# A change to a kernel

A Trainium2 kernel in raw Bass. Each change is traced through the code before it is run; then its result is given, and at the end why.

## The inputs

From the reference program:

~~~python
kernel_name = 'mk_dlrm_tower_d1_rec_r8_e07e4a'
~~~

The reference program's inputs, by name, type and shape:

~~~text
dense_ctx: float32 [512, 16]
ids: int32 [512, 27]
tbl_0: float32 [1250, 128]
tbl_1: float32 [12500, 128]
tbl_2: float32 [1250, 128]
tbl_3: float32 [1250, 128]
tbl_4: float32 [1000, 128]
tbl_5: float32 [1000, 128]
tbl_6: float32 [1000, 128]
tbl_7: float32 [12500, 128]
tbl_8: float32 [12500, 128]
tbl_9: float32 [125000, 128]
tbl_10: float32 [1000, 128]
tbl_11: float32 [1250, 128]
tbl_12: float32 [12500, 128]
tbl_13: float32 [12500, 128]
tbl_14: float32 [1000, 128]
tbl_15: float32 [1250, 128]
tbl_16: float32 [12500, 128]
tbl_17: float32 [1250, 128]
tbl_18: float32 [1000, 128]
tbl_19: float32 [1250, 128]
tbl_20: float32 [12500, 128]
tbl_21: float32 [12500, 128]
tbl_22: float32 [1000, 128]
tbl_23: float32 [1000, 128]
tbl_24: float32 [1000, 128]
tbl_25: float32 [1250, 128]
tbl_26: float32 [1250, 128]
W_top1: float32 [367, 512]
b_top1: float32 [512]
W_top2: float32 [512, 256]
b_top2: float32 [256]
W_top3: float32 [256, 1]
~~~

## The kernel

This version passes the check below.

~~~python
import numpy as np
import concourse.bass as bass
from concourse import mybir
from contextlib import ExitStack
B = 512
F = 27
D = 128
ND = 16
H1, H2 = 512, 256
P = 128
T = B // P
SLOT = 32
GS = P // SLOT
GROUPS = P // GS
UNIT = 8
UNITS = GROUPS // UNIT
Q = P // SLOT
K1 = 7
BANK = 512
ROWS_OH = 1000
CH = 8
CR = ROWS_OH // CH
ONEHOT = [4, 5, 6, 10, 14, 18]
X = len(ONEHOT)
NT = 4
GATHERED = [f for f in range(F) if f not in ONEHOT]
NGF = len(GATHERED)
ORDER = ONEHOT + GATHERED
TG = [(a, min(a + 4, NGF)) for a in range(0, NGF, 4)]
NTG = len(TG)
MC = H1 // P
MC2 = H2 // P
def tower(nc, ids, ids_t, dense_t, tbls, w1, w2, cols, y):
    fp32 = mybir.dt.float32
    i32 = mybir.dt.int32
    ALU = mybir.AluOpType
    ACT = mybir.ActivationFunctionType
    with ExitStack() as ctx:
        def sb(name, shape, dt=fp32):
            return ctx.enter_context(nc.sbuf_tensor(name, shape, dt))
        def pb(name, shape):
            return ctx.enter_context(nc.psum_tensor(name, shape, fp32))
        def sem(name):
            return ctx.enter_context(nc.semaphore(name))
        ids_sb = sb("ids_sb", [P, T, F], i32)
        ids_bc = sb("ids_bc", [CR, X, B], i32)
        tbl_sb = sb("tbl_sb", [CR, NT, CH * D])
        onehot = sb("onehot", [CR, 2, CH, B])
        row_i = sb("row_i", [P, CH], i32)
        row_no = sb("row_no", [P, CH])
        emb = sb("emb", [P, T, NGF, D])
        embT = sb("embT", [P, T, P, SLOT])
        ident = sb("ident", [P, P])
        dots = sb("dots", [P, T, K1, P])
        w1_sb = sb("w1_sb", [P, K1, H1])
        w2_sb = sb("w2_sb", [P, MC, H2])
        cols_sb = sb("cols_sb", [P, MC + 2 * MC2])
        b1_sb = cols_sb[:, 0:MC]
        b2_sb = cols_sb[:, MC:MC + MC2]
        w3_sb = cols_sb[:, MC + MC2:MC + 2 * MC2]
        h1 = sb("h1", [P, MC, P])
        h2 = sb("h2", [P, MC2, P])
        y_sb = sb("y_sb", [1, B])
        tp = pb("tp", [P, 2, BANK])
        gram = [pb(f"gram{i}", [P, 2, BANK]) for i in range(2)]
        half = [pb(f"half{i}", [P, 4, P]) for i in range(2)]
        s_ids = sem("s_ids")
        s_idsbc = sem("s_idsbc")
        s_tbl = [sem(f"s_tbl{n}") for n in range(X)]
        s_w1 = sem("s_w1")
        s_wr = sem("s_wr")
        s_dense = sem("s_dense")
        s_rowi = sem("s_rowi")
        s_row = sem("s_row")
        s_id0 = sem("s_id0")
        s_ident = sem("s_ident")
        s_zero = sem("s_zero")
        s_oh = sem("s_oh")
        s_gat = [[sem(f"s_gat{t}_{g}") for g in range(NTG)] for t in range(T)]
        s_tp = sem("s_tp")
        s_tpfree = sem("s_tpfree")
        s_embA = sem("s_embA")
        s_gram = sem("s_gram")
        s_dotsa = sem("s_dotsa")
        s_dotsv = sem("s_dotsv")
        s_ps1 = sem("s_ps1")
        s_h1a = sem("s_h1a")
        s_h1v = sem("s_h1v")
        s_ps2 = sem("s_ps2")
        s_h2a = sem("s_h2a")
        s_h2v = sem("s_h2v")
        s_ps3 = sem("s_ps3")
        s_y = sem("s_y")
        s_out = sem("s_out")
        block = ctx.enter_context(nc.Block())
        fills = []
        for n in range(X):
            fills.append(("oh", n))
            if n == 2:
                fills += [("tp", 0, g) for g in range(NTG)]
        for t in range(1, T):
            fills += [("tp", t, g) for g in range(NTG)]
        fill_no = {w: i for i, w in enumerate(fills)}
        @block.sync
        def _(sp):
            sp.dma_start(ids_sb[:], ids.rearrange("(t p) f -> p t f", p=P)).then_inc(s_ids, 16)
            for n, f in enumerate(ONEHOT):
                sp.dma_start(ids_bc[:, n, :], ids_t[f:f + 1, :].broadcast_to([CR, B])).then_inc(s_idsbc, 16)
            for n, f in enumerate(ONEHOT):
                if n >= NT:
                    sp.wait_ge(s_tp, fill_no[("oh", n - NT)] + 1)
                sp.dma_start(tbl_sb[:, n % NT, :], tbls[f].rearrange("(p c) d -> p (c d)", c=CH)).then_inc(s_tbl[n], 16)
            sp.wait_ge(s_y, T)
            sp.dma_start(y, y_sb[:, :]).then_inc(s_out, 16)
            sp.wait_ge(s_out, 16)
        @block.gpsimd
        def _(pool):
            nc.gpsimd.iota(row_i[:], pattern=[[1, CH]], base=0, channel_multiplier=CH).then_inc(s_rowi, 1)
            nc.gpsimd.memset(ident[:], 0.0).then_inc(s_id0, 1)
            pool.wait_ge(s_id0, 1)
            nc.gpsimd.affine_select(out=ident[:], in_=ident[:], compare_op=ALU.not_equal, fill=1.0, base=0,
                                    pattern=[[-1, P]], channel_multiplier=1).then_inc(s_ident, 1)
            pool.wait_ge(s_ids, 16)
            for t in range(T):
                for g, (a, e) in enumerate(TG):
                    for n in range(a, e):
                        f = GATHERED[n]
                        nc.gpsimd.indirect_dma_start(
                            out=emb[:, t, n, :], out_offset=None, in_=tbls[f],
                            in_offset=bass.IndirectOffsetOnAxis(ap=ids_sb[:, t, f:f + 1], axis=0),
                        ).then_inc(s_gat[t][g], 16)
        def evac_fill(eng, copy, what):
            i = fill_no[what]
            eng.wait_ge(s_tp, i + 1)
            if what[0] == "oh":
                n = what[1]
                copy(embT[:, :, :, n].rearrange("p t b -> p (t b)"), tp[:, i % 2, :]).then_inc(s_tpfree if i % 2 == 0 else s_embA, 1)
            else:
                _, t, g = what
                a, e = TG[g]
                copy(embT[:, t, :, X + a:X + e],
                     tp[:, i % 2, 0:(e - a) * P].rearrange("p (f b) -> p b f", f=e - a)).then_inc(
                         s_tpfree if i % 2 == 0 else s_embA, 1)
        def evac_unit(eng, copy, t, u, samples, final):
            i = t * UNITS + u
            eng.wait_ge(s_gram, i + 1)
            for s in samples:
                for q in range(Q):
                    nk = min(K1, F - 1 - K1 * q)
                    src = gram[i % 2][SLOT * s:SLOT * s + F, :, 0:4 * GS * F].rearrange(
                        "p h (g s j) -> p h g s j", g=4, s=GS)[:, :, :, s, K1 * q:K1 * q + nk]
                    dst = dots[SLOT * q:SLOT * q + F, t, 0:nk, :].rearrange(
                        "p k (u h g s) -> p u h g s k", u=UNITS, h=2, g=4)[:, u, :, :, s, :]
                    last = copy(dst, src)
            last.then_inc(final, 1)
        @block.vector
        def _(dve):
            nc.vector.memset(dots[:], 0.0).then_inc(s_zero, 1)
            nc.vector.memset(embT[:, :, :, F:SLOT].rearrange("p t b s -> p (t b) s"), 0.0).then_inc(s_zero, 1)
            dve.wait_ge(s_rowi, 1)
            nc.vector.tensor_copy(row_no[:], row_i[:]).then_inc(s_row, 1)
            dve.wait_ge(s_row, 1)
            dve.wait_ge(s_zero, 2)
            dve.wait_ge(s_idsbc, 16 * X)
            def make_onehot(n):
                if n >= 2:
                    dve.wait_ge(s_tp, fill_no[("oh", n - 2)] + 1)
                for c in range(CH):
                    nc.vector.tensor_scalar(onehot[:, n % 2, c, :], ids_bc[:, n, :], row_no[0:CR, c:c + 1], None,
                                            ALU.is_equal).then_inc(s_oh, 1)
            made = 0
            for i, what in enumerate(fills):
                if what[0] == "oh":
                    while made < min(X, what[1] + 2):
                        make_onehot(made)
                        made += 1
                elif what[1] > 0:
                    break
                if i % 2 == 0:
                    evac_fill(dve, nc.vector.tensor_copy, what)
            for t in range(T):
                if t > 0:
                    for g in range(NTG):
                        if fill_no[("tp", t, g)] % 2 == 0:
                            evac_fill(dve, nc.vector.tensor_copy, ("tp", t, g))
                for u in range(UNITS):
                    evac_unit(dve, nc.vector.tensor_copy, t, u, (2, 3), s_dotsv)
                dve.wait_ge(s_ps1, t * 2 + 2)
                for m in (2, 3):
                    nc.vector.tensor_scalar(h1[:, m, :], half[1][:, m - 2, :], b1_sb[:, m:m + 1], 0.0, ALU.add,
                                            ALU.max).then_inc(s_h1v, 1)
                dve.wait_ge(s_ps2, t * MC2 + 2)
                nc.vector.tensor_scalar(h2[:, 1, :], half[1][:, 2, :], b2_sb[:, 1:2], 0.0, ALU.add,
                                        ALU.max).then_inc(s_h2v, 1)
                dve.wait_ge(s_ps3, t + 1)
                nc.vector.tensor_copy(y_sb[:, t * P:(t + 1) * P], half[0][0:1, 3, :]).then_inc(s_y, 1)
        @block.scalar
        def _(act):
            act.dma_start(w1_sb[:], w1).then_inc(s_w1, 16)
            act.dma_start(w2_sb[:], w2.rearrange("(c p) n -> p c n", p=P)).then_inc(s_wr, 16)
            act.dma_start(cols_sb[:], cols).then_inc(s_wr, 16)
            act.wait_ge(s_zero, 2)
            act.dma_start(dots[3 * SLOT:3 * SLOT + ND, :, K1 - 1, :],
                          dense_t.rearrange("n (t b) -> n t b", t=T)).then_inc(s_dense, 16)
            for i, what in enumerate(fills):
                if what[0] == "tp" and what[1] > 0:
                    break
                if i % 2 == 1:
                    evac_fill(act, nc.scalar.copy, what)
            act.wait_ge(s_wr, 32)
            for t in range(T):
                if t > 0:
                    for g in range(NTG):
                        if fill_no[("tp", t, g)] % 2 == 1:
                            evac_fill(act, nc.scalar.copy, ("tp", t, g))
                for u in range(UNITS):
                    evac_unit(act, nc.scalar.copy, t, u, (0, 1), s_dotsa)
                act.wait_ge(s_ps1, t * 2 + 1)
                for m in (0, 1):
                    nc.scalar.activation(h1[:, m, :], half[0][:, m, :], ACT.Relu, bias=b1_sb[:, m:m + 1]).then_inc(s_h1a, 1)
                act.wait_ge(s_ps2, t * MC2 + 1)
                nc.scalar.activation(h2[:, 0, :], half[0][:, 2, :], ACT.Relu, bias=b2_sb[:, 0:1]).then_inc(s_h2a, 1)
        @block.tensor
        def _(pe):
            def tp_free(i):
                if i >= 2:
                    pe.wait_ge(s_tpfree if i % 2 == 0 else s_embA, i // 2)
            def one_hot(n):
                i = fill_no[("oh", n)]
                tp_free(i)
                pe.wait_ge(s_tbl[n], 16)
                for c in range(CH):
                    pe.wait_ge(s_oh, n * CH + c + 1)
                    last = nc.tensor.matmul(tp[:, i % 2, :], tbl_sb[:, n % NT, c * D:(c + 1) * D], onehot[:, n % 2, c, :],
                                            start=(c == 0), stop=(c == CH - 1))
                last.then_inc(s_tp, 1)
            def transposes(t, g):
                i = fill_no[("tp", t, g)]
                tp_free(i)
                a, e = TG[g]
                pe.wait_ge(s_gat[t][g], 16 * (e - a))
                for n in range(a, e):
                    last = nc.tensor.transpose(tp[:, i % 2, (n - a) * P:(n - a + 1) * P], emb[:, t, n, :], ident[:])
                last.then_inc(s_tp, 1)
            pe.wait_ge(s_ident, 1)
            for what in fills:
                if what[0] == "oh":
                    one_hot(what[1])
                elif what[1] == 0:
                    transposes(0, what[2])
            for t in range(T):
                if t > 0:
                    for g in range(NTG):
                        transposes(t, g)
                n_even = (fill_no[("tp", t, NTG - 1)] + 2) // 2
                n_odd = (fill_no[("tp", t, NTG - 1)] + 1) // 2
                if t == 0:
                    n_even = (fill_no[("oh", X - 1)] + 2) // 2
                    n_odd = (fill_no[("oh", X - 1)] + 1) // 2
                    pe.wait_ge(s_zero, 2)
                pe.wait_ge(s_tpfree, n_even)
                pe.wait_ge(s_embA, n_odd)
                for u in range(UNITS):
                    i = t * UNITS + u
                    if i >= 2:
                        pe.wait_ge(s_dotsa, i - 1)
                        pe.wait_ge(s_dotsv, i - 1)
                    for g in range(UNIT):
                        b0 = (u * UNIT + g) * GS
                        last = nc.tensor.matmul(gram[i % 2][:, g // 4, (g % 4) * GS * F:(g % 4 + 1) * GS * F],
                                                embT[:, t, b0:b0 + GS, :].rearrange("p b s -> p (b s)"),
                                                embT[:, t, b0:b0 + GS, 0:F],
                                                start=True, stop=True)
                    last.then_inc(s_gram, 1)
                if t == 0:
                    pe.wait_ge(s_w1, 16)
                    pe.wait_ge(s_wr, 32)
                    pe.wait_ge(s_dense, 16)
                pe.wait_ge(s_dotsa, UNITS * (t + 1))
                pe.wait_ge(s_dotsv, UNITS * (t + 1))
                if t > 0:
                    pe.wait_ge(s_y, t)
                for m in range(MC):
                    for k in range(K1):
                        last = nc.tensor.matmul(half[m // 2][:, m % 2, :], w1_sb[:, k, m * P:(m + 1) * P], dots[:, t, k, :],
                                                start=(k == 0), stop=(k == K1 - 1))
                    if m % 2 == 1:
                        last.then_inc(s_ps1, 1)
                for m2 in range(MC2):
                    for m in range(MC):
                        pe.wait_ge(s_h1a if m < 2 else s_h1v, 2 * t + 2)
                        last = nc.tensor.matmul(half[m2][:, 2, :], w2_sb[:, m, m2 * P:(m2 + 1) * P],
                                                h1[:, m, :], start=(m == 0), stop=(m == MC - 1))
                    last.then_inc(s_ps2, 1)
                for m2 in range(MC2):
                    pe.wait_ge(s_h2a if m2 == 0 else s_h2v, t + 1)
                    last = nc.tensor.matmul(half[0][0:1, 3, :], w3_sb[:, m2:m2 + 1], h2[:, m2, :],
                                            start=(m2 == 0), stop=(m2 == MC2 - 1))
                last.then_inc(s_ps3, 1)
def kernel(**inputs):
    import concourse.bacc as bacc
    from concourse.bass_utils import run_bass_kernel_spmd as run
    nc = bacc.Bacc("TRN2", target_bir_lowering=False, num_devices=1)
    arrays = {}
    def give(name, a):
        a = np.ascontiguousarray(a)
        arrays[name] = a
        return nc.dram_tensor(name, a.shape, mybir.dt.from_np(a.dtype), kind="ExternalInput").ap()
    w_top1 = np.asarray(inputs["W_top1"])
    w1 = np.zeros((P, K1, H1), w_top1.dtype)
    for j in range(F - 1):
        for i in range(j + 1, F):
            hi, lo = max(ORDER[i], ORDER[j]), min(ORDER[i], ORDER[j])
            w1[SLOT * (j // K1) + i, j % K1] = w_top1[hi * (hi - 1) // 2 + lo]
    w1[3 * SLOT:3 * SLOT + ND, K1 - 1] = w_top1[F * (F - 1) // 2:]
    ids = give("ids_dram", inputs["ids"])
    ids_t = give("ids_t_dram", np.asarray(inputs["ids"]).T)
    dense_t = give("dense_t_dram", np.asarray(inputs["dense_ctx"]).T)
    tbls = [give(f"tbl_{f}_dram", inputs[f"tbl_{f}"]) for f in range(F)]
    w1 = give("w1_dram", w1)
    w2 = give("w2_dram", inputs["W_top2"])
    columns = [np.asarray(inputs[n]).reshape(-1, P) for n in ("b_top1", "b_top2", "W_top3")]
    cols = give("cols_dram", np.concatenate(columns).T)
    y = nc.dram_tensor("y_dram", (B, 1), mybir.dt.float32, kind="ExternalOutput").ap()
    tower(nc, ids, ids_t, dense_t, tbls, w1, w2, cols, y.rearrange("b o -> o b"))
    r = run(nc, [arrays], core_ids=[0])
    return r.results[0]["y_dram"]
~~~

## The check

Each version is built for the chip and then run in the instruction-level simulator with its race detector on. The run must end, and the outputs must be finite and agree with the reference within bounds. A version can fail by a data race, a semaphore race, a deadlock, NaN or inf, wrong values, a read of memory that it has not written, or a refusal by the build. The simulator fills memory that was never written with NaN and refuses most reads of bytes that still belong to an earlier tile.

## Change 1, to the kernel above

~~~diff
--- before.py
+++ after.py
@@ -14,9 +14,13 @@
 GROUPS = P // GS
 UNIT = 8
 UNITS = GROUPS // UNIT
+US = UNIT * GS
 Q = P // SLOT
-K1 = 7
 BANK = 512
+HALF = (F - 1) // 2
+MERGED = HALF + 1
+K1 = -(-MERGED // Q)
+DENSE_Q, DENSE_K = Q - 1, MERGED - K1 * (Q - 1)
 ROWS_OH = 1000
 CH = 8
 CR = ROWS_OH // CH
@@ -24,17 +28,29 @@
 X = len(ONEHOT)
 NT = 4
 GATHERED = [f for f in range(F) if f not in ONEHOT]
-NGF = len(GATHERED)
+NG = len(GATHERED)
 ORDER = ONEHOT + GATHERED
-TG = [(a, min(a + 4, NGF)) for a in range(0, NGF, 4)]
+TRANS = 4
+TG = [(a, min(a + TRANS, NG)) for a in range(0, NG, TRANS)]
 NTG = len(TG)
 MC = H1 // P
 MC2 = H2 // P
-def tower(nc, ids, ids_t, dense_t, tbls, w1, w2, cols, y):
-    fp32 = mybir.dt.float32
-    i32 = mybir.dt.int32
+def fill_order():
+    early = [("tr", t, g) for t in (0, 1) for g in range(NTG)]
+    order = []
+    for n in range(X):
+        order.append(("oh", n))
+        if n >= 2:
+            order += early[:3]
+            early = early[3:]
+    return order + early + [("tr", t, g) for t in range(2, T) for g in range(NTG)]
+def tower(nc, ids, ids_t, dense_t, tbls, w1, w2, cols, pick, y):
+    fp32, bf16, i32, u16 = (mybir.dt.float32, mybir.dt.bfloat16, mybir.dt.int32, mybir.dt.uint16)
     ALU = mybir.AluOpType
     ACT = mybir.ActivationFunctionType
+    FILLS = fill_order()
+    FILL_NO = {w: i for i, w in enumerate(FILLS)}
+    EARLY = [w for w in FILLS if w[0] == "oh" or w[1] < 2]
     with ExitStack() as ctx:
         def sb(name, shape, dt=fp32):
             return ctx.enter_context(nc.sbuf_tensor(name, shape, dt))
@@ -44,83 +60,89 @@
             return ctx.enter_context(nc.semaphore(name))
         ids_sb = sb("ids_sb", [P, T, F], i32)
         ids_bc = sb("ids_bc", [CR, X, B], i32)
-        tbl_sb = sb("tbl_sb", [CR, NT, CH * D])
+        table = sb("table", [CR, NT, CH * D])
         onehot = sb("onehot", [CR, 2, CH, B])
-        row_i = sb("row_i", [P, CH], i32)
+        row_int = sb("row_int", [P, CH], i32)
         row_no = sb("row_no", [P, CH])
-        emb = sb("emb", [P, T, NGF, D])
+        emb = sb("emb", [P, T, NG, D])
         embT = sb("embT", [P, T, P, SLOT])
-        ident = sb("ident", [P, P])
-        dots = sb("dots", [P, T, K1, P])
+        ident = sb("ident", [P, P], bf16)
+        dots = sb("dots", [P, T, 2, K1, P])
+        pick_sb = sb("pick_sb", [P, K1], i32)
         w1_sb = sb("w1_sb", [P, K1, H1])
         w2_sb = sb("w2_sb", [P, MC, H2])
         cols_sb = sb("cols_sb", [P, MC + 2 * MC2])
         b1_sb = cols_sb[:, 0:MC]
         b2_sb = cols_sb[:, MC:MC + MC2]
         w3_sb = cols_sb[:, MC + MC2:MC + 2 * MC2]
-        h1 = sb("h1", [P, MC, P])
-        h2 = sb("h2", [P, MC2, P])
+        h1 = sb("h1", [P, MC, 2 * P])
+        h2 = sb("h2", [P, MC2, 2 * P])
         y_sb = sb("y_sb", [1, B])
-        tp = pb("tp", [P, 2, BANK])
-        gram = [pb(f"gram{i}", [P, 2, BANK]) for i in range(2)]
-        half = [pb(f"half{i}", [P, 4, P]) for i in range(2)]
-        s_ids = sem("s_ids")
-        s_idsbc = sem("s_idsbc")
-        s_tbl = [sem(f"s_tbl{n}") for n in range(X)]
-        s_w1 = sem("s_w1")
-        s_wr = sem("s_wr")
-        s_dense = sem("s_dense")
-        s_rowi = sem("s_rowi")
-        s_row = sem("s_row")
-        s_id0 = sem("s_id0")
-        s_ident = sem("s_ident")
-        s_zero = sem("s_zero")
-        s_oh = sem("s_oh")
-        s_gat = [[sem(f"s_gat{t}_{g}") for g in range(NTG)] for t in range(T)]
-        s_tp = sem("s_tp")
-        s_tpfree = sem("s_tpfree")
-        s_embA = sem("s_embA")
-        s_gram = sem("s_gram")
-        s_dotsa = sem("s_dotsa")
-        s_dotsv = sem("s_dotsv")
-        s_ps1 = sem("s_ps1")
-        s_h1a = sem("s_h1a")
-        s_h1v = sem("s_h1v")
-        s_ps2 = sem("s_ps2")
-        s_h2a = sem("s_h2a")
-        s_h2v = sem("s_h2v")
-        s_ps3 = sem("s_ps3")
-        s_y = sem("s_y")
-        s_out = sem("s_out")
+        fill = pb("fill", [P, 2, BANK])
+        gram = [pb(f"gram{i}", [P, UNIT, P]) for i in range(2)]
+        layer = [pb(f"layer{i}", [P, BANK]) for i in range(2)]
+        emb_h = emb[:].bitcast(bf16).rearrange("p t n (d h) -> p t n h d", h=2)
+        fill_h = fill[:].bitcast(bf16).rearrange("p i (n h b) -> p i n h b", h=2, b=P)
+        fill_u = fill[:].bitcast(u16).rearrange("p i (n h b) -> p i b n h", h=2, b=P)
+        embT_u = embT[:].bitcast(u16).rearrange("p t b (s h) -> p t b s h", h=2)
+        ids_in = sem("ids_in")
+        idsbc_in = [sem(f"idsbc_in{n}") for n in range(X)]
+        table_in = [sem(f"table_in{n}") for n in range(X)]
+        w1_in = sem("w1_in")
+        rest_in = sem("rest_in")
+        dense_in = sem("dense_in")
+        gathered = [[sem(f"gathered{t}_{g}") for g in range(NTG)] for t in range(T)]
+        row_made = sem("row_made")
+        row_ready = sem("row_ready")
+        ident_zero = sem("ident_zero")
+        ident_ready = sem("ident_ready")
+        zeros_ready = sem("zeros_ready")
+        onehot_ready = sem("onehot_ready")
+        filled = sem("filled")
+        taken_v = sem("taken_v")
+        taken_a = sem("taken_a")
+        gram_ready = sem("gram_ready")
+        dots_a = sem("dots_a")
+        dots_v = sem("dots_v")
+        merged = sem("merged")
+        layer1_ready = sem("layer1_ready")
+        h1_a = sem("h1_a")
+        h1_v = sem("h1_v")
+        layer2_ready = sem("layer2_ready")
+        h2_a = sem("h2_a")
+        h2_v = sem("h2_v")
+        layer3_ready = sem("layer3_ready")
+        y_ready = sem("y_ready")
+        y_out = sem("y_out")
         block = ctx.enter_context(nc.Block())
-        fills = []
-        for n in range(X):
-            fills.append(("oh", n))
-            if n == 2:
-                fills += [("tp", 0, g) for g in range(NTG)]
-        for t in range(1, T):
-            fills += [("tp", t, g) for g in range(NTG)]
-        fill_no = {w: i for i, w in enumerate(fills)}
         @block.sync
         def _(sp):
-            sp.dma_start(ids_sb[:], ids.rearrange("(t p) f -> p t f", p=P)).then_inc(s_ids, 16)
+            sp.dma_start(ids_sb[:], ids.rearrange("(t p) f -> p t f", p=P)).then_inc(ids_in, 16)
             for n, f in enumerate(ONEHOT):
-                sp.dma_start(ids_bc[:, n, :], ids_t[f:f + 1, :].broadcast_to([CR, B])).then_inc(s_idsbc, 16)
-            for n, f in enumerate(ONEHOT):
+                if n == NT:
+                    sp.dma_start(w1_sb[:], w1).then_inc(w1_in, 16)
                 if n >= NT:
-                    sp.wait_ge(s_tp, fill_no[("oh", n - NT)] + 1)
-                sp.dma_start(tbl_sb[:, n % NT, :], tbls[f].rearrange("(p c) d -> p (c d)", c=CH)).then_inc(s_tbl[n], 16)
-            sp.wait_ge(s_y, T)
-            sp.dma_start(y, y_sb[:, :]).then_inc(s_out, 16)
-            sp.wait_ge(s_out, 16)
+                    sp.wait_ge(filled, FILL_NO[("oh", n - NT)] + 1)
+                sp.dma_start(ids_bc[:, n, :], ids_t[f:f + 1, :].broadcast_to([CR, B])).then_inc(idsbc_in[n], 16)
+                sp.dma_start(table[:, n % NT, :], tbls[f].rearrange("(p c) d -> p (c d)", c=CH)).then_inc(
+                    table_in[n], 16)
+            sp.dma_start(w2_sb[:], w2.rearrange("(c p) n -> p c n", p=P)).then_inc(rest_in, 16)
+            sp.dma_start(cols_sb[:], cols).then_inc(rest_in, 16)
+            sp.dma_start(pick_sb[:], pick).then_inc(rest_in, 16)
+            sp.wait_ge(zeros_ready, 2)
+            sp.dma_start(dots[DENSE_Q * SLOT:DENSE_Q * SLOT + ND, :, 0, DENSE_K, :],
+                         dense_t.rearrange("n (t b) -> n t b", t=T)).then_inc(dense_in, 16)
+            sp.wait_ge(y_ready, 3)
+            sp.dma_start(y, y_sb[:, :]).then_inc(y_out, 16)
+            sp.wait_ge(y_out, 16)
         @block.gpsimd
         def _(pool):
-            nc.gpsimd.iota(row_i[:], pattern=[[1, CH]], base=0, channel_multiplier=CH).then_inc(s_rowi, 1)
-            nc.gpsimd.memset(ident[:], 0.0).then_inc(s_id0, 1)
-            pool.wait_ge(s_id0, 1)
+            nc.gpsimd.iota(row_int[:], pattern=[[1, CH]], base=0, channel_multiplier=CH).then_inc(row_made, 1)
+            nc.gpsimd.memset(ident[:], 0.0).then_inc(ident_zero, 1)
+            pool.wait_ge(ident_zero, 1)
             nc.gpsimd.affine_select(out=ident[:], in_=ident[:], compare_op=ALU.not_equal, fill=1.0, base=0,
-                                    pattern=[[-1, P]], channel_multiplier=1).then_inc(s_ident, 1)
-            pool.wait_ge(s_ids, 16)
+                                    pattern=[[-1, P]], channel_multiplier=1).then_inc(ident_ready, 1)
+            pool.wait_ge(ids_in, 16)
             for t in range(T):
                 for g, (a, e) in enumerate(TG):
                     for n in range(a, e):
@@ -128,175 +150,188 @@
                         nc.gpsimd.indirect_dma_start(
                             out=emb[:, t, n, :], out_offset=None, in_=tbls[f],
                             in_offset=bass.IndirectOffsetOnAxis(ap=ids_sb[:, t, f:f + 1], axis=0),
-                        ).then_inc(s_gat[t][g], 16)
-        def evac_fill(eng, copy, what):
-            i = fill_no[what]
-            eng.wait_ge(s_tp, i + 1)
+                        ).then_inc(gathered[t][g], 16)
+        def take_fill(eng, copy, taken, what):
+            i = FILL_NO[what]
+            eng.wait_ge(filled, i + 1)
             if what[0] == "oh":
-                n = what[1]
-                copy(embT[:, :, :, n].rearrange("p t b -> p (t b)"), tp[:, i % 2, :]).then_inc(s_tpfree if i % 2 == 0 else s_embA, 1)
+                copy(embT[:, :, :, what[1]].rearrange("p t b -> p (t b)"), fill[:, i % 2, :]).then_inc(taken, 1)
             else:
                 _, t, g = what
                 a, e = TG[g]
-                copy(embT[:, t, :, X + a:X + e],
-                     tp[:, i % 2, 0:(e - a) * P].rearrange("p (f b) -> p b f", f=e - a)).then_inc(
-                         s_tpfree if i % 2 == 0 else s_embA, 1)
-        def evac_unit(eng, copy, t, u, samples, final):
+                copy(embT_u[:, t, :, X + a:X + e, :], fill_u[:, i % 2, :, 0:e - a, :]).then_inc(taken, 1)
+        def take_unit(eng, copy, taken, t, u, samples):
             i = t * UNITS + u
-            eng.wait_ge(s_gram, i + 1)
+            eng.wait_ge(gram_ready, i + 1)
             for s in samples:
                 for q in range(Q):
-                    nk = min(K1, F - 1 - K1 * q)
-                    src = gram[i % 2][SLOT * s:SLOT * s + F, :, 0:4 * GS * F].rearrange(
-                        "p h (g s j) -> p h g s j", g=4, s=GS)[:, :, :, s, K1 * q:K1 * q + nk]
-                    dst = dots[SLOT * q:SLOT * q + F, t, 0:nk, :].rearrange(
-                        "p k (u h g s) -> p u h g s k", u=UNITS, h=2, g=4)[:, u, :, :, s, :]
+                    nk = min(K1, MERGED - K1 * q)
+                    c = SLOT * s + K1 * q
+                    one = gram[i % 2][SLOT * s:SLOT * (s + 1), :, c:c + nk]
+                    src = bass.AP(tensor=one.tensor, offset=one.offset, ap=[one.ap[0], one.ap[1], [HALF, 2], one.ap[2]])
+                    dst = dots[SLOT * q:SLOT * (q + 1), t, :, 0:nk, u * US:(u + 1) * US].rearrange(
+                        "p h k (g s) -> p s g h k", s=GS)[:, s]
                     last = copy(dst, src)
-            last.then_inc(final, 1)
+            last.then_inc(taken, 1)
         @block.vector
         def _(dve):
-            nc.vector.memset(dots[:], 0.0).then_inc(s_zero, 1)
-            nc.vector.memset(embT[:, :, :, F:SLOT].rearrange("p t b s -> p (t b) s"), 0.0).then_inc(s_zero, 1)
-            dve.wait_ge(s_rowi, 1)
-            nc.vector.tensor_copy(row_no[:], row_i[:]).then_inc(s_row, 1)
-            dve.wait_ge(s_row, 1)
-            dve.wait_ge(s_zero, 2)
-            dve.wait_ge(s_idsbc, 16 * X)
             def make_onehot(n):
+                dve.wait_ge(idsbc_in[n], 16)
                 if n >= 2:
-                    dve.wait_ge(s_tp, fill_no[("oh", n - 2)] + 1)
+                    dve.wait_ge(filled, FILL_NO[("oh", n - 2)] + 1)
                 for c in range(CH):
                     nc.vector.tensor_scalar(onehot[:, n % 2, c, :], ids_bc[:, n, :], row_no[0:CR, c:c + 1], None,
-                                            ALU.is_equal).then_inc(s_oh, 1)
-            made = 0
-            for i, what in enumerate(fills):
-                if what[0] == "oh":
-                    while made < min(X, what[1] + 2):
-                        make_onehot(made)
-                        made += 1
-                elif what[1] > 0:
-                    break
+                                            ALU.is_equal).then_inc(onehot_ready, 1)
+            def take_tile(t):
+                for u in range(UNITS):
+                    i = t * UNITS + u
+                    take_unit(dve, nc.vector.tensor_copy, dots_v, t, u, (2, 3))
+                    dve.wait_ge(dots_v, i + 1)
+                    dve.wait_ge(dots_a, i + 1)
+                    b = slice(u * US, (u + 1) * US)
+                    nc.vector.copy_predicated(dots[:, t, 0, :, b], pick_sb[:].unsqueeze(2).broadcast_to([P, K1, US]),
+                                              dots[:, t, 1, :, b]).then_inc(merged, 1)
+            def layers(r, t0, t1):
+                n = (t1 - t0) * P
+                dve.wait_ge(layer1_ready, 2 * r + 2)
+                for m in (2, 3):
+                    nc.vector.tensor_scalar(h1[:, m, 0:n], layer[1][:, (m - 2) * n:(m - 1) * n], b1_sb[:, m:m + 1],
+                                            0.0, ALU.add, ALU.max).then_inc(h1_v, 1)
+                dve.wait_ge(layer2_ready, 2 * r + 2)
+                nc.vector.tensor_scalar(h2[:, 1, 0:n], layer[1][:, 0:n], b2_sb[:, 1:2], 0.0, ALU.add,
+                                        ALU.max).then_inc(h2_v, 1)
+                dve.wait_ge(layer3_ready, r + 1)
+                nc.vector.tensor_copy(y_sb[:, t0 * P:t1 * P], layer[0][0:1, 2 * P:2 * P + n]).then_inc(y_ready, 1)
+            dve.wait_ge(row_made, 1)
+            nc.vector.tensor_copy(row_no[:], row_int[:]).then_inc(row_ready, 1)
+            dve.wait_ge(row_ready, 1)
+            make_onehot(0)
+            make_onehot(1)
+            nc.vector.memset(embT[:, :, :, F:SLOT].rearrange("p t b s -> p (t b) s"), 0.0).then_inc(zeros_ready, 1)
+            nc.vector.memset(dots[DENSE_Q * SLOT:P, :, :, DENSE_K:K1, :].rearrange("p t h k b -> p (t h) (k b)"),
+                             0.0).then_inc(zeros_ready, 1)
+            for i, what in enumerate(EARLY):
                 if i % 2 == 0:
-                    evac_fill(dve, nc.vector.tensor_copy, what)
-            for t in range(T):
-                if t > 0:
-                    for g in range(NTG):
-                        if fill_no[("tp", t, g)] % 2 == 0:
-                            evac_fill(dve, nc.vector.tensor_copy, ("tp", t, g))
-                for u in range(UNITS):
-                    evac_unit(dve, nc.vector.tensor_copy, t, u, (2, 3), s_dotsv)
-                dve.wait_ge(s_ps1, t * 2 + 2)
-                for m in (2, 3):
-                    nc.vector.tensor_scalar(h1[:, m, :], half[1][:, m - 2, :], b1_sb[:, m:m + 1], 0.0, ALU.add,
-                                            ALU.max).then_inc(s_h1v, 1)
-                dve.wait_ge(s_ps2, t * MC2 + 2)
-                nc.vector.tensor_scalar(h2[:, 1, :], half[1][:, 2, :], b2_sb[:, 1:2], 0.0, ALU.add,
-                                        ALU.max).then_inc(s_h2v, 1)
-                dve.wait_ge(s_ps3, t + 1)
-                nc.vector.tensor_copy(y_sb[:, t * P:(t + 1) * P], half[0][0:1, 3, :]).then_inc(s_y, 1)
+                    take_fill(dve, nc.vector.tensor_copy, taken_v, what)
+                if what[0] == "oh" and what[1] + 2 < X:
+                    make_onehot(what[1] + 2)
+            dve.wait_ge(rest_in, 48)
+            dve.wait_ge(dense_in, 16)
+            take_tile(0)
+            take_tile(1)
+            layers(0, 0, 2)
+            for t in (2, 3):
+                for g in range(NTG):
+                    if FILL_NO[("tr", t, g)] % 2 == 0:
+                        take_fill(dve, nc.vector.tensor_copy, taken_v, ("tr", t, g))
+                take_tile(t)
+                layers(t - 1, t, t + 1)
         @block.scalar
         def _(act):
-            act.dma_start(w1_sb[:], w1).then_inc(s_w1, 16)
-            act.dma_start(w2_sb[:], w2.rearrange("(c p) n -> p c n", p=P)).then_inc(s_wr, 16)
-            act.dma_start(cols_sb[:], cols).then_inc(s_wr, 16)
-            act.wait_ge(s_zero, 2)
-            act.dma_start(dots[3 * SLOT:3 * SLOT + ND, :, K1 - 1, :],
-                          dense_t.rearrange("n (t b) -> n t b", t=T)).then_inc(s_dense, 16)
-            for i, what in enumerate(fills):
-                if what[0] == "tp" and what[1] > 0:
-                    break
+            def take_tile(t):
+                for u in range(UNITS):
+                    take_unit(act, nc.scalar.copy, dots_a, t, u, (0, 1))
+            def layers(r, t0, t1):
+                n = (t1 - t0) * P
+                act.wait_ge(layer1_ready, 2 * r + 1)
+                for m in (0, 1):
+                    nc.scalar.activation(h1[:, m, 0:n], layer[0][:, m * n:(m + 1) * n], ACT.Relu,
+                                         bias=b1_sb[:, m:m + 1]).then_inc(h1_a, 1)
+                act.wait_ge(layer2_ready, 2 * r + 1)
+                nc.scalar.activation(h2[:, 0, 0:n], layer[0][:, 0:n], ACT.Relu, bias=b2_sb[:, 0:1]).then_inc(h2_a, 1)
+            for i, what in enumerate(EARLY):
                 if i % 2 == 1:
-                    evac_fill(act, nc.scalar.copy, what)
-            act.wait_ge(s_wr, 32)
-            for t in range(T):
-                if t > 0:
-                    for g in range(NTG):
-                        if fill_no[("tp", t, g)] % 2 == 1:
-                            evac_fill(act, nc.scalar.copy, ("tp", t, g))
-                for u in range(UNITS):
-                    evac_unit(act, nc.scalar.copy, t, u, (0, 1), s_dotsa)
-                act.wait_ge(s_ps1, t * 2 + 1)
-                for m in (0, 1):
-                    nc.scalar.activation(h1[:, m, :], half[0][:, m, :], ACT.Relu, bias=b1_sb[:, m:m + 1]).then_inc(s_h1a, 1)
-                act.wait_ge(s_ps2, t * MC2 + 1)
-                nc.scalar.activation(h2[:, 0, :], half[0][:, 2, :], ACT.Relu, bias=b2_sb[:, 0:1]).then_inc(s_h2a, 1)
+                    take_fill(act, nc.scalar.copy, taken_a, what)
+            act.wait_ge(rest_in, 48)
+            act.wait_ge(zeros_ready, 2)
+            take_tile(0)
+            take_tile(1)
+            layers(0, 0, 2)
+            for t in (2, 3):
+                for g in range(NTG):
+                    if FILL_NO[("tr", t, g)] % 2 == 1:
+                        take_fill(act, nc.scalar.copy, taken_a, ("tr", t, g))
+                take_tile(t)
+                layers(t - 1, t, t + 1)
         @block.tensor
         def _(pe):
-            def tp_free(i):
+            def bank_free(i):
                 if i >= 2:
-                    pe.wait_ge(s_tpfree if i % 2 == 0 else s_embA, i // 2)
+                    pe.wait_ge(taken_v if i % 2 == 0 else taken_a, i // 2)
             def one_hot(n):
-                i = fill_no[("oh", n)]
-                tp_free(i)
-                pe.wait_ge(s_tbl[n], 16)
+                i = FILL_NO[("oh", n)]
+                bank_free(i)
+                pe.wait_ge(table_in[n], 16)
                 for c in range(CH):
-                    pe.wait_ge(s_oh, n * CH + c + 1)
-                    last = nc.tensor.matmul(tp[:, i % 2, :], tbl_sb[:, n % NT, c * D:(c + 1) * D], onehot[:, n % 2, c, :],
-                                            start=(c == 0), stop=(c == CH - 1))
-                last.then_inc(s_tp, 1)
+                    pe.wait_ge(onehot_ready, n * CH + c + 1)
+                    last = nc.tensor.matmul(fill[:, i % 2, :], table[:, n % NT, c * D:(c + 1) * D],
+                                            onehot[:, n % 2, c, :], start=(c == 0), stop=(c == CH - 1))
+                last.then_inc(filled, 1)
             def transposes(t, g):
-                i = fill_no[("tp", t, g)]
-                tp_free(i)
+                i = FILL_NO[("tr", t, g)]
+                bank_free(i)
                 a, e = TG[g]
-                pe.wait_ge(s_gat[t][g], 16 * (e - a))
+                pe.wait_ge(gathered[t][g], 16 * (e - a))
                 for n in range(a, e):
-                    last = nc.tensor.transpose(tp[:, i % 2, (n - a) * P:(n - a + 1) * P], emb[:, t, n, :], ident[:])
-                last.then_inc(s_tp, 1)
-            pe.wait_ge(s_ident, 1)
-            for what in fills:
-                if what[0] == "oh":
-                    one_hot(what[1])
-                elif what[1] == 0:
-                    transposes(0, what[2])
-            for t in range(T):
-                if t > 0:
-                    for g in range(NTG):
-                        transposes(t, g)
-                n_even = (fill_no[("tp", t, NTG - 1)] + 2) // 2
-                n_odd = (fill_no[("tp", t, NTG - 1)] + 1) // 2
-                if t == 0:
-                    n_even = (fill_no[("oh", X - 1)] + 2) // 2
-                    n_odd = (fill_no[("oh", X - 1)] + 1) // 2
-                    pe.wait_ge(s_zero, 2)
-                pe.wait_ge(s_tpfree, n_even)
-                pe.wait_ge(s_embA, n_odd)
+                    for h in range(2):
+                        last = nc.tensor.transpose(fill_h[:, i % 2, n - a, h, :], emb_h[:, t, n, h, :], ident[:])
+                last.then_inc(filled, 1)
+            def products(t):
+                done = max(FILL_NO[("tr", t, NTG - 1)], FILL_NO[("oh", X - 1)]) + 1
+                pe.wait_ge(taken_v, (done + 1) // 2)
+                pe.wait_ge(taken_a, done // 2)
                 for u in range(UNITS):
                     i = t * UNITS + u
                     if i >= 2:
-                        pe.wait_ge(s_dotsa, i - 1)
-                        pe.wait_ge(s_dotsv, i - 1)
+                        pe.wait_ge(dots_a, i - 1)
+                        pe.wait_ge(dots_v, i - 1)
                     for g in range(UNIT):
-                        b0 = (u * UNIT + g) * GS
-                        last = nc.tensor.matmul(gram[i % 2][:, g // 4, (g % 4) * GS * F:(g % 4 + 1) * GS * F],
-                                                embT[:, t, b0:b0 + GS, :].rearrange("p b s -> p (b s)"),
-                                                embT[:, t, b0:b0 + GS, 0:F],
-                                                start=True, stop=True)
-                    last.then_inc(s_gram, 1)
-                if t == 0:
-                    pe.wait_ge(s_w1, 16)
-                    pe.wait_ge(s_wr, 32)
-                    pe.wait_ge(s_dense, 16)
-                pe.wait_ge(s_dotsa, UNITS * (t + 1))
-                pe.wait_ge(s_dotsv, UNITS * (t + 1))
-                if t > 0:
-                    pe.wait_ge(s_y, t)
+                        b = (u * UNIT + g) * GS
+                        both = embT[:, t, b:b + GS, :].rearrange("p b s -> p (b s)")
+                        last = nc.tensor.matmul(gram[i % 2][:, g, :], both, both, start=True, stop=True)
+                    last.then_inc(gram_ready, 1)
+            def layers(r, t0, t1):
+                n = (t1 - t0) * P
+                if r > 0:
+                    pe.wait_ge(y_ready, r)
+                pe.wait_ge(merged, UNITS * t1)
                 for m in range(MC):
                     for k in range(K1):
-                        last = nc.tensor.matmul(half[m // 2][:, m % 2, :], w1_sb[:, k, m * P:(m + 1) * P], dots[:, t, k, :],
+                        last = nc.tensor.matmul(layer[m // 2][:, m % 2 * n:(m % 2 + 1) * n],
+                                                w1_sb[:, k, m * P:(m + 1) * P], dots[:, t0:t1, 0, k, :],
                                                 start=(k == 0), stop=(k == K1 - 1))
                     if m % 2 == 1:
-                        last.then_inc(s_ps1, 1)
+                        last.then_inc(layer1_ready, 1)
                 for m2 in range(MC2):
                     for m in range(MC):
-                        pe.wait_ge(s_h1a if m < 2 else s_h1v, 2 * t + 2)
-                        last = nc.tensor.matmul(half[m2][:, 2, :], w2_sb[:, m, m2 * P:(m2 + 1) * P],
-                                                h1[:, m, :], start=(m == 0), stop=(m == MC - 1))
-                    last.then_inc(s_ps2, 1)
+                        pe.wait_ge(h1_a if m < 2 else h1_v, 2 * r + 2)
+                        if m == 0 and m2 == 1:
+                            pe.wait_ge(h1_v, 2 * r + 2)
+                        last = nc.tensor.matmul(layer[m2][:, 0:n], w2_sb[:, m, m2 * P:(m2 + 1) * P], h1[:, m, 0:n],
+                                                start=(m == 0), stop=(m == MC - 1))
+                    last.then_inc(layer2_ready, 1)
                 for m2 in range(MC2):
-                    pe.wait_ge(s_h2a if m2 == 0 else s_h2v, t + 1)
-                    last = nc.tensor.matmul(half[0][0:1, 3, :], w3_sb[:, m2:m2 + 1], h2[:, m2, :],
+                    pe.wait_ge(h2_a if m2 == 0 else h2_v, r + 1)
+                    last = nc.tensor.matmul(layer[0][0:1, 2 * P:2 * P + n], w3_sb[:, m2:m2 + 1], h2[:, m2, 0:n],
                                             start=(m2 == 0), stop=(m2 == MC2 - 1))
-                last.then_inc(s_ps3, 1)
+                last.then_inc(layer3_ready, 1)
+            pe.wait_ge(ident_ready, 1)
+            for what in EARLY:
+                if what[0] == "oh":
+                    one_hot(what[1])
+                else:
+                    transposes(what[1], what[2])
+            pe.wait_ge(zeros_ready, 2)
+            products(0)
+            products(1)
+            pe.wait_ge(w1_in, 16)
+            pe.wait_ge(rest_in, 48)
+            layers(0, 0, 2)
+            for t in (2, 3):
+                for g in range(NTG):
+                    transposes(t, g)
+                products(t)
+                layers(t - 1, t, t + 1)
 def kernel(**inputs):
     import concourse.bacc as bacc
     from concourse.bass_utils import run_bass_kernel_spmd as run
@@ -308,11 +343,14 @@
         return nc.dram_tensor(name, a.shape, mybir.dt.from_np(a.dtype), kind="ExternalInput").ap()
     w_top1 = np.asarray(inputs["W_top1"])
     w1 = np.zeros((P, K1, H1), w_top1.dtype)
-    for j in range(F - 1):
-        for i in range(j + 1, F):
+    pick = np.zeros((P, K1), np.int32)
+    for j in range(F):
+        c = j if j < HALF else j - HALF
+        for i in ((j + r) % F for r in range(1, HALF + 1)):
             hi, lo = max(ORDER[i], ORDER[j]), min(ORDER[i], ORDER[j])
-            w1[SLOT * (j // K1) + i, j % K1] = w_top1[hi * (hi - 1) // 2 + lo]
-    w1[3 * SLOT:3 * SLOT + ND, K1 - 1] = w_top1[F * (F - 1) // 2:]
+            w1[SLOT * (c // K1) + i, c % K1] = w_top1[hi * (hi - 1) // 2 + lo]
+            pick[SLOT * (c // K1) + i, c % K1] = j >= HALF
+    w1[DENSE_Q * SLOT:DENSE_Q * SLOT + ND, DENSE_K] = w_top1[F * (F - 1) // 2:]
     ids = give("ids_dram", inputs["ids"])
     ids_t = give("ids_t_dram", np.asarray(inputs["ids"]).T)
     dense_t = give("dense_t_dram", np.asarray(inputs["dense_ctx"]).T)
@@ -321,7 +359,8 @@
     w2 = give("w2_dram", inputs["W_top2"])
     columns = [np.asarray(inputs[n]).reshape(-1, P) for n in ("b_top1", "b_top2", "W_top3")]
     cols = give("cols_dram", np.concatenate(columns).T)
+    pick = give("pick_dram", pick)
     y = nc.dram_tensor("y_dram", (B, 1), mybir.dt.float32, kind="ExternalOutput").ap()
-    tower(nc, ids, ids_t, dense_t, tbls, w1, w2, cols, y.rearrange("b o -> o b"))
+    tower(nc, ids, ids_t, dense_t, tbls, w1, w2, cols, pick, y.rearrange("b o -> o b"))
     r = run(nc, [arrays], core_ids=[0])
     return r.results[0]["y_dram"]
~~~

### Trace

1. The diff in order.
 - Constants: HALF=13, MERGED=14, K1=ceil(14/4)=4, DENSE_Q=3, DENSE_K=2, US=32, UNITS still 4.
 - `fill_order()` interleaves the transposes of tiles 0 and 1 with the one-hot fills.
 - Buffers: `ident` is bf16, `dots` gains an axis of 2, `pick_sb` is new, h1/h2 are doubled; PSUM is `fill`, two `gram` and two `layer`; bf16 and u16 views are added.
 - Semaphores are renamed, with `idsbc_in` per table and a new `merged`.
 - sync takes all the weight DMAs. `take_fill` copies u16. `take_unit` copies two column sets. vector adds `copy_predicated`. tensor transposes halves, runs 128-wide grams, and runs the layers in three rounds of 2, 1 and 1 tiles.
 - Host: w1 is laid out again and `pick` is added.

2. Space. PSUM: `fill` 2 banks, each `gram` 8*128*4 = 4096 B = 2 banks, each `layer` 1 bank: 2+4+2 = 8 exactly. SBUF: dots 14336 to 16384, w1 14336 to 8192, h1 +2048, h2 +1024, ident -256, pick +16. The net change is negative, so SBUF shrinks.

3. Does the merged layout give every pair exactly once? Column j pairs with rows j+1..j+13 mod 27, and 27 is odd, so each unordered pair appears once. For c<13, j=c takes rows c+1..c+13 and j=c+13 takes rows c+14..c+26: disjoint. For c=13 only j=26 is used, with pick 1. The copy reads columns c and c+13 (`[HALF, 2]`), so h=1 is j=c+13, matching `pick = j >= HALF`. The diagonal row has zero weight.

4. Shapes in `take_unit`. q=0,1,2 give nk=4, q=3 gives nk=2. The source is [32, 8, 2, nk]; the destination after `"p h k (g s) -> p s g h k"` and `[:, s]` is [32, 8, 2, nk]. The largest source column is 96+12+1+13 = 122, below 128. Each has three free dims, and dim 0 is kept as the partition step. `gram` is written over all 128 columns, since `both` is the full 4*32 slab.

5. Is anything in `dots` read unwritten? Rows 27..31 of each slot come from embT pads, zeroed by the first memset. For q=0..2 all four k and both h are copied. For q=3, k=0,1 are copied and k=2,3 come from `dots[DENSE_Q * SLOT:P, :, :, DENSE_K:K1, :]`. In that memset t and h merge (strides 1024 and 512) and k and b merge. The dense DMA lands on h=0, k=2, partitions 96..111 after `zeros_ready` 2. `copy_predicated` covers that place, but pick is 0 there (c would be 14), and `dve.wait_ge(dense_in, 16)` comes first. Full coverage holds.

6. Fill numbers: oh0=0, oh1=1, oh2=2, tr 3-5, oh3=6, tr 7-9, oh4=10, tr 11-13, oh5=14, tr 15-17; tile 2 is 18-23, tile 3 is 24-29. Positions in EARLY equal FILL_NO. Even fills go to vector and odd to scalar, and `bank_free(i)` waits i//2 on the matching semaphore. Fill 2 needs taken_v 1 and fill 17 needs taken_a 8 (odd fills 1..15 are eight). products(0): done=15, so taken_v 8 (0..14) and taken_a 7 (1..13). products(1): 9 and 9. products(2): 12 and 12. All are exact.

7. Deadlock in the early part? vector makes one-hots 0 and 1 first, then at i=0 takes fill 0 and makes one-hot 2 under filled 1; at i=1 it makes 3 under filled 2; at i=2 it makes 4 under filled 3; at i=6 it makes 5 under filled 7. tensor never needs one-hot n before those points. sync at n=4 waits filled 1, and at n=5 filled 2. Its later `zeros_ready` wait is met by memsets that stand before the vector loop. No cycle forms. Slot reuse of `table` and `onehot` is covered by those same filled waits.

8. Does scalar race the vector memset, now that it starts evacuating without `zeros_ready`? Fill 1 writes embT slot 1 and the memset writes slots 27..31: disjoint bytes. Before its first write to `dots`, scalar waits `zeros_ready` 2.

9. Grams and merge. Unit i on gram i%2 waits dots_a and dots_v at i-1, which are the completions of unit i-2. Scalar reads partitions 0-63 and vector 64-127, so they use different quadrants of a bank; the Trainium skill's PSUM page states that such accesses do not collide. `copy_predicated` waits both counts at i+1, which covers vector's own copies too; this matters because the vector page says DRAIN does not make a same-engine read safe. Scalar may already be writing unit i+1, in other columns. Its three operands are SBUF, start at partition 0 and have shape [128,4,32]; the mask is int32.

10. Layers, round 0: n=256. m=0 and m=1 fill bank layer[0] one after the other, each 4 matmuls with its own start; the second start clears bits only after the first group ended. Scalar reads after layer1_ready 1 while tensor writes layer[1], another bank. Layer 2 writes layer[0] after h1_a 2. For m2=1 the added h1_v wait guards layer[1], and the m=2 step of m2=0 had already waited it. Layer 3 writes layer[0] at 256..511 after h2_a 1. Rounds 1 and 2 wait y_ready 1 and 2, and layer1_ready reaches 6. `merged` waits 8, 12 and 16 match units done. The final `y_ready` is 3, one per round.

11. Later order: after round 0, vector and scalar take fills 18..23 as tensor issues them, then grams, then layers. tensor's fill 20 waits taken_v 10, reachable once vector ends round 0, which waits on tensor's layer 3, issued earlier. No cycle.

12. The half-word transposes. `emb_h[:, t, n, h, :]` is bf16 with step 2; output `fill_h` is 128 contiguous bf16 and `ident` is bf16. The output dtype equals the input dtype, which the PSUM page requires of transposes. Each run is even and starts on 4 bytes, so that page's pairing warning is met. Four features times two halves times 256 B = 2048 B: one bank.

13. Does the reassembly restore the fp32 word? `fill_u` is viewed [b, n, h] and `embT_u` [b, s, h]; h=0 is the low half on both sides. Copies are u16 to u16, integers below 65536, exact through fp32 on either engine. No narrow PSUM write is made by them.

14. Could low halves that look like bf16 NaN spoil the result? About one in 256 random low halves has an all-ones exponent. A real multiply by zeros would spread NaN through a column. The PSUM page says that transposes write their input dtype uncast, which points to movement of bits; the Trainium skill does not say outright that a NaN pattern passes intact, nor whether a check on the way looks at the bf16 view. The u16 evacuation avoids any float view afterwards. This remains open but leans towards safe.

15. Weighing: semaphores, banks, coverage and host layout all close. The riskiest new access is the bf16 transpose of raw fp32 halves, closed as far as the printed lines go by `fill_h[:, i % 2, n - a, h, :]` having the input's dtype and by the u16 copy. Should it fail, NaN is the likeliest form. The forecast is a pass.

Verdict before the run: it passes the check (chance of passing: 71 in 100).

### Result

The version passed the check.

## Why change 1 passed

A near version failed with a data race:

~~~text
RaceCondition: Single-core race (core 0)
WRITE(dots) without proper synchronization with prior op WRITE(dots) that updates dense_in to 16, but this WRITE only waited on dense_in >= 0. The prior op is SDMA packets on HWDGE queue of SP (qSPDynamicHW) engines 0,1,2,3,4,5,6,7,8,9,10,11,12,13,14,15 (#17 on engine 0).
Prior Instruction I-72 :  SP DMACopy wait:S[zeros_ready]>=2 out=[dt.float32@dots_set+393472:[[4096, 16], [1024, 4], [1, 128]]] in=[dt.float32@dense_t_dram_set:[[128, 64], [1, 1], [1, 128]]] queue=qSPDynamicHW mode=Copy oob_is_err=True cce_op=AluOpType.bypass single_packet=False ant_dge_precooked=False  update:S[dense_in]+=16
[cut]
~~~

From that version to this one:

~~~diff
--- before.py
+++ after.py
@@ -217,4 +217,5 @@
                     make_onehot(what[1] + 2)
             dve.wait_ge(rest_in, 48)
+            dve.wait_ge(dense_in, 16)
             take_tile(0)
             take_tile(1)
@@ -326,5 +327,4 @@
             pe.wait_ge(w1_in, 16)
             pe.wait_ge(rest_in, 48)
-            pe.wait_ge(dense_in, 16)
             layers(0, 0, 2)
             for t in (2, 3):
~~~

The riskiest place is the dense block inside `dots`. The SP DMA writes partitions 96 to 111 at h=0, k=2: the message's offset 393472 is 96·4096 + 2·128. `copy_predicated` names `dots[:, t, 0, :, b]` as its output, all 128 partitions and all four k, so it covers that block. The host's `pick` is 0 there, but the checker counts the whole output as written. The unit copies cannot be the partner: for q=3 they write only k=0 and k=1.

In this version `dve.wait_ge(dense_in, 16)` stands before `take_tile(0)`, so the DMA has landed before the first merge. Tensor needs no wait of its own: `pe.wait_ge(merged, UNITS * t1)` comes after merges that follow that wait.

The near version kept `pe.wait_ge(dense_in, 16)` on tensor and had none on vector. That protects the matmul's read, not the merges of tiles 0 and 1. Its message reports a WRITE(dots) that waited only on `dense_in >= 0`, against I-72. The second write is cut from the message; it is likely the first `copy_predicated`. The rule, that two overlapping writes need an order even where the mask is 0, is inferred from the message and the host's `pick`; the printed part of the message names no mask. Whether a masked element disturbs the bytes on a chip is not run.

The trace in hindsight. Step 5 decided it: it set `copy_predicated` against the dense place, noted that pick is 0 there, and closed with `dve.wait_ge(dense_in, 16)`, the very line that the near version lacked. Step 15 instead ranked the bf16 transposes as riskiest; that is a ranking, and no false fact. Recounted: fills 0 to 29, taken counts 8/7, 9/9 and 12/12, `merged` 8, 12 and 16, largest gram column 122, PSUM 8 banks. 

Step 14 rested on a guess about NaN patterns. The pass settles that doubt for the simulator on these inputs only; a chip was not run.

To carry over. When a predicated copy is added over a buffer that a DMA also fills, treat its whole output pattern as written, masked places included, and check that its own engine waits for that DMA; a wait on the later reader does not order the two writes.
